# A change to a kernel

A Trainium2 kernel in raw Bass. Each change is traced through the code before it is run; then its result is given, and at the end why.

## The inputs

From the reference program:

~~~python
kernel_name = 'mk_recurrent_d2_jaxref_r8_bc4d9f'
~~~

The reference program's inputs, by name, type and shape:

~~~text
L0_attn_x: float32 [16, 256, 128]
L0_attn_gamma: float32 [128]
L0_attn_w_q: float32 [128, 1024]
L0_attn_w_kv: float32 [128, 2048]
L0_attn_null_kv: float32 [16, 4, 64]
L0_attn_q_scale: float32 [64]
L0_attn_k_scale: float32 [64]
L0_attn_w_out: float32 [1024, 128]
L0_ffn_gate_W: float32 [128, 8]
L0_ffn_gate_b: float32 [8]
L0_ffn_W1: float32 [8, 128, 512]
L0_ffn_b1: float32 [8, 512]
L0_ffn_W2: float32 [8, 512, 128]
L0_ffn_b2: float32 [8, 128]
L1_attn_Wq: float32 [128, 128]
L1_attn_Wk: float32 [128, 128]
L1_attn_Wv: float32 [128, 128]
L1_attn_Wfc: float32 [128, 128]
L1_attn_bfc: float32 [128]
L1_attn_gamma: float32 [128]
L1_attn_beta: float32 [128]
L1_ffn_Wg: float32 [128, 8]
L1_ffn_W1: float32 [8, 128, 512]
L1_ffn_b1: float32 [8, 512]
L1_ffn_W2: float32 [8, 512, 128]
L1_ffn_b2: float32 [8, 128]
~~~

## The kernel

This version passes the check below. Parts that the changes do not touch are left out, as marked.

~~~python
import concourse.bass as bass
from concourse import mybir
from contextlib import ExitStack
F32, I32 = mybir.dt.float32, mybir.dt.int32
ACT, ALU, AX = mybir.ActivationFunctionType, mybir.AluOpType, mybir.AxisListType
NB, N, D = 16, 256, 128
P = 128
T = NB * N
NT = T // P
H, DH = 16, 64
HC = H // 2
NNULL = 2
E, DFF = 8, 512
FC = DFF // P
# ... lines 15 to 23 left out
PERIOD = ((4, 11), (4, 27))
# ... lines 25 to 35 left out
EPS = 1e-5
# ... lines 37 to 40 left out
ROW = D + 1
# ... lines 42 to 45 left out
C_ID, C_TRI, C_NB, C_M1, C_W8, C_RS, C_THR, C_JJ = 0, 128, 256, 320, 576, 584, 840, 841
C_END = C_JJ + (NBLK1 + 1)
NPAIR = H // 2
NU, NQ = 12, 8
# ... lines 50 to 63 left out
    if isinstance(b, int) and b >= FB + 2:
        extra = {(1, 1): ("xt", "wt"), (3, 1): ("lg", "fold")}.get((g, part))
    return ring_uses(g, part, more) + ([(extra[b == FB + 2], max(b - FB - 3, 0), 0)] if extra else [])
# ... lines 67 to 73 stand in the diff
for _b in range(NB):
    for _u in step_order(_b):
        RING_AT[_b, _u] = RING_START + len(RING_AT)
RING_ALL = RING_START + len(RING_AT)
UNITS = [(0, 0), (0, 1), (0, 2), (0, 3), (1, 0), (1, 1), (1, 2), (1, 3), (0, 4), (0, 5), (1, 4), (1, 5)]
def block_kernel(nc, a):
# ... lines 80 to 85 left out
    with ctx:
# ... lines 87 to 90 left out
        bank = [ctx.enter_context(nc.psum_tensor(f"bank{i}", [P, 512], F32)) for i in range(8)]
        RING, SBANK, TBANK, MISC, OB = bank[0:2], bank[2:4], bank[4:6], bank[6], bank[7]
        const = sb("const", [P, C_END])
        ident, tri = const[:, C_ID:C_ID + P], const[:, C_TRI:C_TRI + P]
        nbias = const[:, C_NB:C_NB + 64]
        mask1 = const[:, C_M1:C_M1 + 256]
        ones = sb("ones", [P, P])
        fill = sb("fill", [P, FILL])
        pidx = sb("pidx", [P, 1])
        XN = sb("XN", [P, NT, ROW])
        RA = sb("RA", [P, NT * D])
        RS_ = sb("RS_", [P, NT, D])
        small = sb("small", [P, 640])
        qscale, gamma0, gamma1, beta1 = (small[:, i:i + 1] for i in range(4))
        kscale = small[:, 4:5]
        gateb = small[:, 8:16]
        wn = small[:, 16:48]
        bfc = small[:, 48:176]
        MV = small[:, 176:240].rearrange("p (n s) -> p n s", s=2)
        VE, RSTD, T1, T2 = (small[:, 240 + 32 * i:272 + 32 * i] for i in range(4))
        G1W, G2W = small[:, 368:400], small[:, 400:432]
        MSK = small[:, 336:432]
        ST6 = small[:, 432:624].rearrange("p (n s) -> p n s", s=6)
        gw1, gw0 = small[:, 624:632], small[:, 632:640]
# ... lines 115 to 123 left out
        raw = take(2 * 4 * 512).rearrange("p (t n) -> p t n", t=2)
        sq = take(2 * 512).rearrange("p (i n) -> p i n", i=2)
        spare = take(1600)
        qT = take(2 * HC * N).rearrange("p (i c n) -> p i c n", i=2, c=HC)
        kT = take(2 * HC * N).rearrange("p (i c n) -> p i c n", i=2, c=HC)
        alibi = take(H * N).rearrange("p (h n) -> p h n", h=H)
        wqkv = take(3 * H * DH)
# ... lines 131 to 136 left out
        nvw = take(D, 2 * H)
# ... lines 138 to 140 left out
        xa = take(2 * N).rearrange("p (i n) -> p i n", i=2)
        ss = take(64).rearrange("p (t n) -> p t n", t=2)
        rn = take(64).rearrange("p (t n) -> p t n", t=2)
        nw1, nw2, c15, mhalf = take(64), take(64), take(64), take(8)
        xh = take(64).rearrange("p (t n) -> p t n", t=2)
        nkT = take(2 * H)
# ... lines 147 to 158 left out
        XN2 = [buf.rearrange("p (t n) -> p t n", n=D)[:, i] for buf in
               (Vt[:, 1].rearrange("p t n -> p (t n)"), OT1[:, :, :].rearrange("p c n -> p (c n)")) for i in range(NT // 2)]
        pre = rB[:, :, :].rearrange("p c n -> p (c n)")[:, 0:10 * NT].rearrange("p (i j n) -> p i j n", i=5, j=2)
        nkp = rB[:, :, :].rearrange("p c n -> p (c n)")[0:2 * H, 512:640]
        VE2, RSTD2, T3, T4, NMR2 = (pre[:, i] for i in range(5))
# ... lines 164 to 187 left out
        FX, UX, CGX, HALF = take(E + 1), take(E + 1), take(E + 1), take(2 * E)
        FIRST, STEPS = take(2 * (E + 1)), take(2 * (E + 1))
        CMP, RSJ = take(NBLK1 * (E + 1)), take(NBLK1)
# ... lines 191 to 200 left out
        SROWS = take(NSMALL * ROW).rearrange("p (k d) -> p k d", k=NSMALL)
# ... lines 202 to 217 left out
        FFNB = (FFN0, FFN1)
# ... lines 219 to 225 left out
        rowtab = (rowtab0, rowtab1)
        TAB = (TAB0, [FX, UX, CGX, HALF, UNI, FIRST, STEPS, CMP, RSJ])
        OWN = (RA[:, SIZES[5] + SIZES[6] + 4 * D:SIZES[5] + SIZES[6] + 4 * D + NOWN[0] * ROW].rearrange("p (k d) -> p k d", d=ROW), YROWS1)
# ... lines 229 to 244 stand in the diff
                self.eng, self.s, self.n = eng, s, 0
            def __call__(self, ins):
                ins.then_inc(self.s, 1)
# ... lines 248 to 251 left out
        def ring_use(b, use):
            if isinstance(b, int):
                return RING_FIRST.index(use) if b == -1 else RING_AT[b, use]
            return b * RING_STEP + RING_START + step_order(b).index(use)
# ... lines 256 to 265 left out
        def rsqrt(eng, link, out, x, t1, t2, seed=True, rounds=3):
            if seed:
                link(eng.tensor_scalar(t1.bitcast(I32), x.bitcast(I32), 1, None, ALU.logical_shift_right))
                link(eng.tensor_scalar(out.bitcast(I32), t1.bitcast(I32), -1.0, RSQRT_MAGIC, ALU.mult, ALU.add))
                link(eng.tensor_scalar(t2, x, -0.5, None, ALU.mult))
            for _ in range(rounds):
                link(eng.tensor_tensor(t1, out, t2, ALU.mult))
                link(eng.tensor_tensor(t1, t1, out, ALU.mult))
                link(eng.scalar_tensor_tensor(out=out, in0=t1, scalar=1.5, in1=out, op0=ALU.add, op1=ALU.mult))
# ... lines 275 to 291 left out
        def norm_twice(v, link, src, i0, n, stats=True):
            if stats:
                for i in range(i0, i0 + n):
                    ins = v.bn_stats(ST6[:, i], src[:, i])
                link(ins)
            for i in range(i0, i0 + n):
                ins = v.bn_aggr(MV[:, i], ST6[:, i])
            link(ins)
            s = slice(i0, i0 + n)
            v.tensor_scalar(VE2[:, 0, s], MV[:, s, 1], EPS, None, ALU.add)
            link(v.tensor_scalar(VE2[:, 1, s], MV[:, s, 1], 1.0 + EPS, EPS * EPS, ALU.mult, ALU.add))
            rsqrt(v, link, RSTD2[:, :, s], VE2[:, :, s], T3[:, :, s], T4[:, :, s])
            v.scalar_tensor_tensor(out=NMR2[:, :, s], in0=MV[:, s, 0].unsqueeze(1).to_broadcast([P, 2, n]), scalar=-1.0,
                                   in1=RSTD2[:, :, s], op0=ALU.mult, op1=ALU.mult).then_inc(S["stats_ready"], 1)
        def first_norm(act, i0, n, stats):
            act.wait_ge(S["stats_ready"], stats)
            for i in range(i0, i0 + n):
                act.activation(XN[:, i, 0:D], RS_[:, i], ACT.Identity, bias=NMR2[:, 0, i:i + 1], scale=RSTD2[:, 0, i:i + 1])\
                   .then_inc(S["xn_ready"], 1)
# ... lines 311 to 315 left out
        def second_norm(v, i0, n, stats):
            v.wait_ge(S["stats_ready"], stats)
            for i in range(i0, i0 + n):
                v.tensor_scalar(XN2[i], RS_[:, i], MV[:, i, 0:1], RSTD2[:, 1, i:i + 1], ALU.subtract, ALU.mult)\
                 .then_inc(S["xn2_ready"], 1)
        def normalise_tiles(act, src, dst, i0, n, stats, done):
            act.wait_ge(S["stats_ready"], stats)
            for i in range(i0, i0 + n):
                act.activation(dst[:, i], src[:, i], ACT.Identity, bias=NMR[:, i:i + 1], scale=RSTD[:, i:i + 1])\
                   .then_inc(done, 1)
# ... lines 326 to 342 left out
            v.tensor_copy(et(TOT0), te(total[:, 0:256]).rearrange("p t e -> p e t")).then_inc(S["rank_evac"], 1)
# ... lines 344 to 350 left out
        def blocks(v, link, layer, held, nthr, parts=(0, 1)):
            FX, UX, CGX, HALF, UNI, _, _, CMP, _ = TAB[layer]
            cm = CMP[:, 0:E * nthr].rearrange("p (e k) -> p e k", e=E)
            half = HALF.rearrange("p (e k) -> p e k", k=2)
# ... lines 355 to 370 left out
        def owners(v, link, layer):
            FX, _, CGX, _, _, _, _, _, RSJ = TAB[layer]
# ... lines 373 to 379 left out
            v.tensor_scalar(owner[:, 0:n], RSJ[0:1, 0:n], -1.0, float(E - 1), ALU.add, ALU.min).then_inc(S["owner_ready"], 1)
            v.wait_ge(S["owner_ready"], layer + 1)
        def tables(v, link, layer, parts=(0, 1, 2)):
            FX, UX, CGX, _, _, FIRST, STEPS, _, RSJ = TAB[layer]
# ... lines 384 to 420 left out
                v.tensor_copy(slots[:, 0, :], KM0).then_inc(S["slots_ready"], 1)
# ... lines 422 to 466 left out
            v.tensor_copy(RUN, ahead[:, :, n]).then_inc(S["rank_evac"], 1)
# ... lines 468 to 472 left out
            v.tensor_scalar(slots[:, 1, t0:t0 + n], VAL[:, t0:t0 + n, 1], -1.0, None, ALU.mult).then_inc(S["slots_ready"], 1)
# ... lines 474 to 554 left out
        def ffn_sync(sp, layer, nblk, base, scattered, first_rows=None):
# ... lines 556 to 631 left out
        def ffn_tensor(pe, layer, nblk, base, counts, between=None):
            XT, HB, YB = bank[0:2], HBANKS[layer], bank[6:8]
            wb, _, xb, hT, xbT, _, _ = FFNB[layer]
# ... lines 635 to 716 left out
        def ffn_vector(v, layer, nblk, base, counts, flat=2 * NBUF, behind=None, between=None):
            XT, YB = bank[0:2], bank[6:8]
            _, b2b, xb, _, xbT, _, _ = FFNB[layer]
# ... lines 720 to 769 left out
            assert room[0] <= SIZES[1] + SIZES[2]
            return spare[:, room[0] - n:room[0]]
# ... lines 772 to 777 stand in the diff
        set_tiles = lambda m: slice(2 * SETS[m][0], 2 * SETS[m][-1] + 2)
        GROUPS = [(0, 1), (2, 3), (4, 5), (6, 7), (8, 9), (10,)]
# ... lines 780 to 784 left out
        def _(sp):
            def load_x(h):
                s = slice(*XPART[h:h + 2])
# ... lines 788 to 796 stand in the diff
                sp.dma_start(qscale[64 * h:64 * h + 64], a["L0_attn_q_scale"].unsqueeze(1)).then_inc(S["scales_in"], 16)
                sp.dma_start(kscale[64 * h:64 * h + 64], a["L0_attn_k_scale"].unsqueeze(1)).then_inc(S["scales_in"], 16)
            load_x(2)
            sp.dma_start(gateb, a["L0_ffn_gate_b"].unsqueeze(0).to_broadcast([P, E])).then_inc(S["gate_in"], 16)
            sp.dma_start(gw0, a["L0_ffn_gate_W"]).then_inc(S["gate_in"], 16)
            sp.dma_start(nvT, a["nvT"]).then_inc(S["w_in"], 16)
            sp.dma_start(wo0, a["L0_attn_w_out"].rearrange("(c p) n -> p c n", p=P)).then_inc(S["w_in"], 16)
            sp.dma_start(alibi, a["alibi"]).then_inc(S["alibi_in"], 16)
            sp.wait_ge(S["zero_done"], 2)
# ... lines 806 to 848 left out
                next_xa(FB, FB % 2)
                spread(FB)
# ... lines 851 to 862 stand in the diff
                if b - FB < len(SETS):
                    load_set(b - FB)
# ... lines 865 to 868 left out
            sp.wait_ge(S["comb_evac"], NB)
            sp.wait_ge(S["o_scaled"], (NB - 1) * 4)
            sp.dma_start(rdd, cT[2 * H:3 * H, :]).then_inc(S["recip_out"], 16)
            sp.wait_ge(S["recip_out"], NB * 16)
            for i in range(2):
                half = slice(i * NPAIR // 2, (i + 1) * NPAIR // 2)
# ... lines 875 to 892 left out
        def _(pool):
# ... lines 894 to 896 left out
            pool.memset(ones[:, :], 1.0).then_inc(S["ones_ready"], 1)
            pool.memset(mhalf, -0.5).then_inc(S["c15_ready"], 1)
            pool.memset(c15, 1.5).then_inc(S["c15_ready"], 1)
            pool.wait_ge(S["c15_ready"], 2)
            def squares(a_, use, slots=range(NQ)):
                for i in slots:
                    t, k = UNITS[i]
                    pool.wait_ge(S["ring_evac"], use(i) + 1)
                    if i >= 2:
# ... lines 906 to 916 stand in the diff
                        n += 1
                        pool.wait_ge(S["newton"], a_ * 12 + n)
                for t in range(2):
                    for k in range(4):
                        pool.tensor_tensor(raw[:, t, 512 * k:512 * k + 512].rearrange("p (h d) -> p h d", d=DH),
                                           raw[:, t, 512 * k:512 * k + 512].rearrange("p (h d) -> p h d", d=DH),
# ... lines 923 to 934 stand in the diff
                if not last:
                    pool.wait_ge(S["recip_in"], (b + 1) * 32)
                for i in range(4):
                    if last and i % 2 == 0:
                        pool.wait_ge(S[f"recip_half{i // 2}"], 32)
                    pool.wait_ge(S["o_evac"], b * 4 + (i + 1))
                    o = OT[p][:, 2 * i:2 * i + 2]
                    pool.tensor_tensor(o, o, rB[:, 2 * i:2 * i + 2], ALU.mult).then_inc(S["o_scaled"], 1)
# ... lines 943 to 960 left out
                pool.tensor_tensor(NMR[:, s], T1[:, s], RSTD[:, s], ALU.mult).then_inc(S["stats_ready"], 1)
# ... lines 962 to 999 left out
                    scatter_rows(pool, 0, 0, tiles[:n], "scattered")
# ... lines 1001 to 1034 left out
            norm_root(len(SETS) - 1)
# ... lines 1036 to 1039 left out
            last_rows()
            pool.wait_ge(S["filled"], 16 * (1 + NFILL))
            ffn_send(pool, 1, NBLK1, NBLK0)
# ... lines 1043 to 1049 stand in the diff
                    mm = pe.transpose(TBANK[g % 2][:, P * i:P * i + P], XN2[4 * g + i], ident)
                mm.then_inc(S["tok2_T"], 1)
            def logits(g):
                pe.wait_ge(S["gate_in"], 32)
                pe.wait_ge(S["tok2_evac"], g + 1)
                x = RA[:, 512 * g:512 * g + 512] if g else xa[:, :, :].rearrange("p i n -> p (i n)")
                for i in range(4):
                    mm = pe.matmul(OB[:, E * (4 * g + i):E * (4 * g + i + 1)], x[:, P * i:P * i + P], gw0, start=True, stop=True)
                mm.then_inc(S["logits_full"], 1)
# ... lines 1059 to 1062 left out
            def ranks1(g, out):
                t0, n = group_tiles(g)
                within, _, totals = rank_parts(g, out)
# ... lines 1066 to 1071 left out
                pe.matmul(totals[:, 1:n + 1], ones[:, :], M, start=True, stop=True).then_inc(S["rank_full"], 1)
            def turn1(m, out):
                t0, n = first_tile(m), 2 * len(SETS[m])
                pe.wait_ge(S["xn_ready"], NT + t0 + n)
                for i in range(n):
                    mm = pe.transpose(out[:, P * i:P * i + P], XN[:, t0 + i, 0:D], ident)
# ... lines 1078 to 1088 stand in the diff
                if not isinstance(n, int) or n >= 2:
                    pe.wait_ge(S["ring_evac"], n - 1)
                if use[0] == "unit":
                    t, k = UNITS[use[1]]
                    mm = pe.matmul(RING[bnk][:, :], xa[:, p, t * P:(t + 1) * P], wqkv[:, 512 * k:512 * k + 512],
                                   start=True, stop=True)
                elif use[0] == "wt":
                    pe.wait_ge(S["l1w_ready"], 1)
# ... lines 1097 to 1114 left out
            def scores(p, c):
                for t in range(2):
                    n = P * (t + 1)
                    for k in range(2):
                        r = 64 * k
                        mm = pe.matmul(SBANK[k][:, P * t:P * t + n], qT[r:r + 64, p, c, t * P:(t + 1) * P],
                                       kT[r:r + 64, p, c, 0:n], start=True, stop=True)
                mm.then_inc(S["s_full"], 1)
            def null_scores(p):
                for t in range(2):
                    mm = pe.matmul(MISC[:, 32 * t:32 * t + 32], xa[:, p, t * P:(t + 1) * P], wn, start=True, stop=True)
                mm.then_inc(S["sn_full"], 1)
# ... lines 1127 to 1152 left out
                pe.sem_inc(S["comb_seen"], 1)
# ... lines 1154 to 1182 left out
            def step(b, p, i, more=2, before=True, flushed=False):
# ... lines 1184 to 1189 left out
                for c in range(NPAIR):
# ... lines 1191 to 1221 left out
                    first = null_at(b) + 1 if before else NPAIR
                    if c >= first:
# ... lines 1224 to 1226 left out
                        if c == NPAIR - 1 and first > 4:
                            project(b - 1, 1 - p, 3)
                    ring(c, 1)
                    if g is not None and c == 2:
                        pe.wait_ge(S["comb_evac"], b)
                        pe.wait_ge(S["y_evac"], b - 1)
                        ranks1(g, MISC)
            def finish(b, p):
# ... lines 1235 to 1287 stand in the diff
            with pe.Fori(0, (FB - 1) // 2) as i:
                step(i * 2 + 2, 0, i + 1)
                step(i * 2 + 3, 1, i + 1)
            finish(FB, FB % 2)
            pe.wait_ge(S["comb_evac"], FB + 1)
            pe.wait_ge(S["o_evac"], 4 * (FB + 1))
            pe.wait_ge(S["ring_evac"], ring_use(FB, ("unit", NU - 1, 1)) + 1)
# ... lines 1295 to 1344 left out
            def turn_last(m):
                turn1(m, RT).then_inc(S["tok_T"], 1)
# ... lines 1347 to 1353 stand in the diff
            pe.wait_ge(S["o_evac"], 4 * NB)
            turn_last(8)
# ... lines 1356 to 1399 left out
            for n, q in enumerate(BYPE):
                pe.wait_ge(S["diag_ready"], n + 1)
                pe.wait_ge(S[f"y1_in{q}"], 32)
                for t in range(4):
                    for k in range(2):
                        mm = pe.matmul(MIXB[q][:, t * D:(t + 1) * D], DG[:, n, t, k], GA[:, k, 4 * q + t], start=(k == 0), stop=(k == 1))
# ... lines 1406 to 1411 stand in the diff
                w = wqkv[:, 512 * k:512 * k + 512]
# ... lines 1413 to 1421 stand in the diff
            def logits1(m, src):
                t0, n = first_tile(m), 2 * len(SETS[m])
                return act.activation(LG[:, E * t0:E * (t0 + n)], src[:, 0:E * n], ACT.Copy)
            def ring_out(use, n_use, bnk, p):
                act.wait_ge(S["ring_full"], n_use + 1)
                src = RING[bnk]
                kind, n = use[0], use[1]
                if kind == "unit":
                    t, k = UNITS[n]
                    dst = raw[:, t, 512 * k:512 * k + 512] if k < 4 else Vt[:, p, t, 512 * (k - 4):512 * (k - 3)]
# ... lines 1432 to 1448 left out
            def probs(b, p, c, k):
                act.wait_ge(S["ttr_done"], b * 16 + (2 * c + k + 1))
                h = 2 * c + k
                for t in range(2):
                    w = SPb[:, c % 2, 384 * k + P * t:384 * k + P * t + P * (t + 1)]
                    ins = act.activation(w, w, ACT.Exp, bias=nm[:, p, 16 * t + h:16 * t + h + 1], scale=-1.0,
# ... lines 1455 to 1459 left out
            def out_evac(b, p, i):
                act.wait_ge(S["o_full"], b * 4 + (i + 1))
# ... lines 1462 to 1468 stand in the diff
                        ring_out(use, ring_use(b, use), ring_bank(b, use), (p + use[2]) % 2)
                for c in range(NPAIR):
# ... lines 1471 to 1486 left out
                    if c == 4 and x1:
                        second_layer_norm(x1 - 1)
# ... lines 1489 to 1506 stand in the diff
            step(0, 0, before=False, first=(1, 2, 3, 4))
            step(1, 1, first=(0, 1, 2))
# ... lines 1509 to 1530 left out
            def turned1(b):
# ... lines 1532 to 1550 left out
            def last_copy():
                t0, n = group_tiles(5)
                for i in range(n):
                    act.activation(XNC[:, i, 0:D], xr[:, t0 + i], ACT.Identity, bias=NMR[:, t0 + i:t0 + i + 1],
                                   scale=RSTD[:, t0 + i:t0 + i + 1]).then_inc(S["copied"], 1)
# ... lines 1556 to 1600 left out
        @block.vector
        def _(v):
            link = Chain(v, S["dve_step"])
            def sums(a_, i):
                t, k = UNITS[i]
                v.wait_ge(S["sq_done"], a_ * NQ + (i + 1))
                v.tensor_reduce(ss[:, t, 8 * k:8 * k + 8], sq[:, i % 2].rearrange("p (h d) -> p h d", d=DH),
                                AX.X, ALU.add).then_inc(S["ss_done"], 1)
            def seeds(a_):
                x, y, half = (m[:, :, :].rearrange("p t n -> p (t n)") for m in (ss, rn, xh))
                v.wait_ge(S["ss_done"], (a_ + 1) * NQ)
                v.tensor_scalar(x, x, 1e-24, None, ALU.max).then_inc(S["seed_step"], 1)
                v.wait_ge(S["seed_step"], a_ * 2 + 1)
                v.tensor_scalar(half, x, -0.5, None, ALU.mult)
                v.tensor_scalar(y.bitcast(I32), x.bitcast(I32), 1, None, ALU.logical_shift_right)\
                 .then_inc(S["seed_step"], 1)
                v.wait_ge(S["seed_step"], a_ * 2 + 2)
                v.tensor_scalar(y.bitcast(I32), y.bitcast(I32), -1.0, RSQRT_MAGIC,
                                ALU.mult, ALU.add).then_inc(S["seed_done"], 1)
            R = 2 * H
# ... lines 1621 to 1631 stand in the diff
                link(v.tensor_tensor(nk2, nkp, nkp, ALU.mult))
                link(v.tensor_reduce(VE[0:R, 0:1], nk2, AX.X, ALU.add))
# ... lines 1634 to 1665 stand in the diff
                link(v.tensor_tensor(T2, RSTD2[:, 0], VE2[:, 1], ALU.mult))
                link(v.tensor_tensor(T2, T2, RSTD2[:, 1], ALU.mult))
                v.tensor_tensor(te(LOG0), te(OB[:, 0:256]), T2.unsqueeze(2).to_broadcast([P, NT, E]), ALU.mult)\
                 .then_inc(S["lg_read"], 1)
                v.wait_ge(S["lg_read"], 1)
                link(v.tensor_tensor(te(LOG0), te(LOG0), gateb.unsqueeze(1).to_broadcast([P, NT, E]), ALU.add))
            def null_scores(b, p):
                v.wait_ge(S["sn_full"], b + 1)
                v.wait_ge(S["newton"], b * 12 + 12)
                for t in range(2):
                    ins = v.tensor_tensor(snr[:, 32 * t:32 * t + 32].rearrange("p (h n) -> p h n", n=2),
                                          MISC[:, 32 * t:32 * t + 32].rearrange("p (h n) -> p h n", n=2),
                                          rn[:, t, 0:H].unsqueeze(2).to_broadcast([P, H, 2]), ALU.mult)
                ins.then_inc(S["sn_step"], 1)
                v.wait_ge(S["sn_step"], b * 3 + 1)
                v.scalar_tensor_tensor(out=nsn[:, p], in0=snr, scalar=-1.0, in1=nbias, op0=ALU.mult,
                                       op1=ALU.subtract).then_inc(S["sn_step"], 1)
                v.wait_ge(S["sn_step"], b * 3 + 2)
                v.tensor_reduce(nmn[:, p], nsn[:, p].rearrange("p (h n) -> p h n", n=2), AX.X, ALU.min).then_inc(S["sn_step"], 1)
                v.wait_ge(S["sn_step"], b * 3 + 3)
# ... lines 1686 to 1700 left out
                    v.tensor_copy(PTb[:, c % 2, 384 * k:384 * k + 384], TBANK[k][:, 0:384]).then_inc(S["pt_evac"], 1)
# ... lines 1702 to 1705 left out
            def denominators(b, p):
# ... lines 1707 to 1712 left out
                v.reciprocal(comb[:, :, 2 * H:3 * H], dsum.rearrange("p (t h) -> p t h", t=2)).then_inc(S["rd1_done"], 1)
                v.wait_ge(S["rd1_done"], b + 1)
                for t in range(2):
                    ins = v.tensor_tensor(comb[:, t, 0:2 * H].rearrange("p (h n) -> p h n", n=2),
                                          pn[:, 32 * t:32 * t + 32].rearrange("p (h n) -> p h n", n=2),
                                          comb[:, t, 2 * H:3 * H].unsqueeze(2).to_broadcast([P, H, 2]), ALU.mult)
                ins.then_inc(S["comb_ready"], 1)
            def comb_out(b):
# ... lines 1721 to 1727 stand in the diff
                v.tensor_scalar(wturn[:, 3], wv1, T2[:, 0:1], None, ALU.subtract).then_inc(S["l1w_ready"], 1)
            def yT_out(b, p):
                v.wait_ge(S["y_full"], b + 1)
                v.tensor_scalar(OT[p][:, 0, :], MISC[:, 0:N], 0.5, None, ALU.mult).then_inc(S["yT_evac"], 1)
            def y_back(b):
                v.wait_ge(S["y_turned"], b + 1)
                v.tensor_copy(RS_[:, bass.ds(b * 2, 2), :].rearrange("p t d -> p (t d)"), MISC[:, N:2 * N]).then_inc(S["y_evac"], 1)
# ... lines 1735 to 1737 left out
            def norm_rows(m):
                i0, n = first_tile(m), 2 * len(SETS[m])
# ... lines 1740 to 1746 left out
            def step(b, p, more=2, routing=False, before=True, flushed=False, x1=None):
                for c in range(NPAIR):
# ... lines 1749 to 1800 left out
                    if x1 and b + 1 in RANK_STEP and c > 3:
                        if c == 4:
                            v.wait_ge(S["ring_evac"], ring_use(b, ("lg", b - FB - 3, 0)) + 1)
                        mask_part(v, link, RANK_STEP[b + 1], c - 4)
                    if c == NPAIR - 1:
                        denominators(b, p)
# ... lines 1807 to 1827 stand in the diff
            for b in range(FB + 1):
                step(b, b % 2, routing=b == 0, before=b > 0)
# ... lines 1830 to 1963 left out
                v.tensor_tensor(OF[:, 1, sl], OF[:, 1, sl], GA[:, 0, sl], ALU.mult).then_inc(S["mixed_in"], 1)
# ... lines 1965 to 2010 left out
    nkp = np.zeros((2 * H, P), np.float32)
    nvT = np.zeros((P, HC, 2 * H), np.float32)
    for h in range(H):
        half = slice(DH * (h % 2), DH * (h % 2) + DH)
# ... lines 2015 to 2018 left out
        w2 = np.asarray(inputs[f'L{l}_ffn_W2']).reshape(E, FC, P, D).transpose(0, 2, 1, 3).reshape(E, P, DFF)
# ... lines 2020 to 2032 left out
~~~

## The check

Each version is built for the chip and then run in the instruction-level simulator with its race detector on. The run must end, and the outputs must be finite and agree with the reference within bounds. A version can fail by a data race, a semaphore race, a deadlock, NaN or inf, wrong values, a read of memory that it has not written, or a refusal by the build. The simulator fills memory that was never written with NaN and refuses most reads of bytes that still belong to an earlier tile. The race detector takes semaphore waits and drains, with what follows from them, as order. Queue order serves between TensorE's matmuls and transposes, except in the row-tile case below; on another engine it does not order a compute instruction's write after an earlier compute instruction's read, whatever the distance. It also counts as data races, when nothing orders them, two engines on one PSUM bank and 32-partition quadrant, reads included; two matmuls from different row tiles of one tiling mode into one bank and quadrant; and two Pool instructions in which different Q7 cores both read or both write the same 16 partitions, the cores being counted from each operand's start partition. A wait on an engine's compute instruction covers its earlier compute instructions. Most reads of SBUF or PSUM bytes last written under another tensor's name are refused, padding included.

## Change 1, to the kernel above

~~~diff
--- before.py
+++ after.py
@@ -67,7 +67,8 @@
 def step_order(b):
     return [u for g in range(NPAIR) for part in (0, 1) for u in step_uses(b, g, part)]
 RING_FIRST = [("unit", u, 0) for u in range(NU)] + [("qk", 0, 0)] + \
-             [use for i in range(1, 8) for use in (("qk", i, 0), ("unit", i - 1, 1))] + [("unit", 7, 1)]
+             [use for i in range(1, 5) for use in (("qk", i, 0), ("unit", i - 1, 1))] + \
+             [("qk", i, 0) for i in range(5, 8)] + [("unit", i, 1) for i in range(4, 8)]
 RING_START = len(RING_FIRST)
 RING_STEP = len(step_order(0))
 RING_AT = {}
@@ -229,16 +230,16 @@
         th = RA[:, SIZES[5] + SIZES[6]:SIZES[5] + SIZES[6] + 4 * D].rearrange("p (i n) -> p i n", i=2)
         LG0 = OT1[:, :, :].rearrange("p c n -> p (c n)")
         S = {n: sem(n) for n in (
-            "const_in", "x_in0", "x_in1", "x_in2", "gate_in", "gate1_in", "gamma_in", "wq_in", "wkv_in", "wq_scaled", "wkv_scaled", "nkp_in", "alibi_in", "lg_read", "nv_full", "nv_evac", "scales_in", "w_in", "zero_done", "xe_zero", "ones_ready", "c15_ready", "dve_step",
+            "const_in", "ident_in", "wk_in", "wv_in", "wv_scaled", "xn2_late", "x_in0", "x_in1", "x_in2", "gate_in", "gamma_in", "wq_in", "wq_scaled", "wk_scaled", "nkp_in", "alibi_in", "lg_read", "null_full", "null_evac", "sq_act", "late_seeds", "late_roots", "scales_in", "w_in", "zero_done", "xe_zero", "ones_ready", "c15_ready", "dve_step",
             "stats_ready", "xn_ready", "xn2_ready", "tok_T", "tok_evac", "tok2_T", "tok2_evac", "logits_full", "lg_evac", "mask_ready",
-            "rank_full", "rank_evac", "scale_ready", "nk_ready", "nk_full", "nk_evac", "wqT_full", "wqT_evac", "wn_full", "wn_evac", "owner_ready", "slots_ready", "scattered",
-            "xa_in0", "xa_in1", "ring_full", "ring_evac", "sq_done", "ss_done", "seed_done", "newton", "qn_done", "seed_step", "pn_scaled",
+            "rank_full", "rank_evac", "scale_ready", "nk_ready", "wqT_evac", "owner_ready", "slots_ready", "scattered",
+            "xa_in0", "xa_in1", "ring_full", "ring_evac", "sq_done", "ss_done", "seed_done", "newton", "qn_done", "seed_step",
             "sn_full", "s_full", "scores_seen", "ttr_done", "sn_step", "exp_done", "nsub_done", "pn_done", "den_step", "pt_full",
-            "pt_evac", "comb_ready", "comb_seen", "sp_seen", "comb_full", "comb_evac", "recip_out", "recip_in", "o_full", "o_evac", "o_scaled",
+            "pt_evac", "comb_ready", "comb_seen", "comb_full", "comb_evac", "recip_out", "recip_in", "o_full", "o_evac", "o_scaled",
             "y_full", "y_evac", "yT_evac", "y_turned",
             *[f"rows_in{q}" for q in range(NBUF)], *[f"w_in{q}" for q in range(NBUF)], "xT_full", "xT_evac", "h_full", "gelu_done",
             "ye_full", "ye_evac", "send_seen", *[f"sent{q}" for q in range(NPLACES)], "ids_ready", "filled", "x1_in0", "x1_in1", "tanh_done", "y_ready", "gated", "rows_known", "root_step",
-            *[f"y1_in{q}" for q in range(8)], "second_scaled", "first", "tables_ready", "turned1", "mixed", "silu_done", "mixed_in", "l1w_in", "l1w_ready", "z1_full", "z1_evac", "v1_full", "v1_evac", "s1_full", "ttr1_done", "exp1_done", "pt1_full",
+            *[f"y1_in{q}" for q in range(8)], "second_scaled", "first", "tables_ready", "mixed", "silu_done", "mixed_in", "l1w_ready", "z1_full", "z1_evac", "v1_full", "v1_evac", "s1_full", "ttr1_done", "exp1_done", "pt1_full",
             "pt1_evac", "o1_full", "rd1_done", "rd_layer1", "o1_done", "attn1_done", "copied", "pads_ready", "first3", "copy_ids", "recip_half0", "recip_half1", "gate_exp", "single_rows", "norm_kept", "diag_ready", "mixed_sums", "out_ready", "out_done", "wexp")}
         class Chain:
             def __init__(self, eng, s):
@@ -772,6 +773,9 @@
         M1_0, RANK0, INC0, ROWS0, CNT0, PZ0, KM0 = (behind_tables(n) for n in (256, 256, 256, 256, 64, NT, NT))
         LOG0, EQ0, TOT0, MX0 = LG0[:, 0:256], LG0[:, 256:512], LG0[:, 512:768], LG0[:, 768:768 + NT]
         xr = RA[:, :].rearrange("p (t d) -> p t d", d=D)
+        FIRST_SQ = [qkT[:, 1].rearrange("p c n -> p (c n)")[:, 512 * i:512 * i + 512] for qkT in (qT, kT) for i in range(4)]
+        XN2_DVE, XN2_ACT = (0, 4, 5), (1, 2, 3, 6, 7)
+        SQ_POOL, SQ_ACT = (0, 2, 4), (1, 3, 5, 6, 7)
         XPART = (0, 4, 16, NT)
         SETS = [(0, 1), (2, 3), (4, 5), (6, 7)] + [(b,) for b in range(8, NB - 2)] + [(NB - 2, NB - 1)]
         first_tile = lambda m: 2 * SETS[m][0]
@@ -788,9 +792,11 @@
                 sp.dma_start(RS_[:, s], x_v[:, s]).then_inc(S[f"x_in{h}"], 16)
             load_x(0)
             sp.dma_start(gamma0, a["L0_attn_gamma"].unsqueeze(1)).then_inc(S["gamma_in"], 16)
-            sp.dma_start(const[:, :], a["const"]).then_inc(S["const_in"], 16)
+            sp.dma_start(ident, a["const"][:, C_ID:C_ID + P]).then_inc(S["ident_in"], 16)
             sp.dma_start(wqkv[:, 0:H * DH], a["L0_attn_w_q"]).then_inc(S["wq_in"], 16)
-            sp.dma_start(wqkv[:, H * DH:3 * H * DH], a["L0_attn_w_kv"]).then_inc(S["wkv_in"], 16)
+            sp.dma_start(wqkv[:, H * DH:2 * H * DH], a["L0_attn_w_kv"][:, 0:H * DH]).then_inc(S["wk_in"], 16)
+            sp.dma_start(wqkv[:, 2 * H * DH:3 * H * DH], a["L0_attn_w_kv"][:, H * DH:2 * H * DH]).then_inc(S["wv_in"], 16)
+            sp.dma_start(const[:, C_ID + P:C_END], a["const"][:, C_ID + P:C_END]).then_inc(S["const_in"], 16)
             sp.dma_start(nkp, a["nkp"]).then_inc(S["nkp_in"], 16)
             load_x(1)
             for h in range(2):
@@ -851,12 +857,12 @@
             ffn_sync(sp, 0, NBLK0, 0, 16 * NT, attention_between)
             all_sent(sp, 0)
             load_set(0)
-            sp.dma_start(gamma1, a["L1_attn_gamma"].unsqueeze(1)).then_inc(S["l1w_in"], 16)
-            sp.dma_start(beta1, a["L1_attn_beta"].unsqueeze(1)).then_inc(S["l1w_in"], 16)
-            sp.dma_start(bfc, a["L1_attn_bfc"].unsqueeze(0).to_broadcast([P, D])).then_inc(S["l1w_in"], 16)
+            sp.dma_start(gamma1, a["L1_attn_gamma"].unsqueeze(1)).then_inc(S["w_in"], 16)
+            sp.dma_start(beta1, a["L1_attn_beta"].unsqueeze(1)).then_inc(S["w_in"], 16)
+            sp.dma_start(bfc, a["L1_attn_bfc"].unsqueeze(0).to_broadcast([P, D])).then_inc(S["w_in"], 16)
             for w, name in ((wq1, "L1_attn_Wq"), (wk1, "L1_attn_Wk"), (wv1, "L1_attn_Wv"), (wfc, "L1_attn_Wfc")):
-                sp.dma_start(w, a[name]).then_inc(S["l1w_in"], 16)
-            sp.dma_start(gw1, a["L1_ffn_Wg"]).then_inc(S["gate1_in"], 16)
+                sp.dma_start(w, a[name]).then_inc(S["w_in"], 16)
+            sp.dma_start(gw1, a["L1_ffn_Wg"]).then_inc(S["gate_in"], 16)
             for b in range(FB + 1, NB):
                 if b > FB + 1:
                     spread(b - 1)
@@ -906,11 +912,13 @@
                         pool.wait_ge(S["ss_done"], a_ * NQ + (i - 1))
                     r = raw[:, t, 512 * k:512 * k + 512]
                     pool.tensor_tensor(sq[:, i % 2], r, r, ALU.mult).then_inc(S["sq_done"], 1)
-            def normalise(a_):
+            def normalise(a_, newton=True):
                 pool.wait_ge(S["seed_done"], a_ + 1)
                 y, n = rn[:, :, :].rearrange("p t n -> p (t n)"), 0
                 x = xh[:, :, :].rearrange("p t n -> p (t n)")
-                for _ in range(3):
+                if not newton:
+                    pool.wait_ge(S["newton"], (a_ + 1) * 12)
+                for _ in range(3 if newton else 0):
                     for out, i0, i1, op in ((nw1, y, y, ALU.mult), (nw2, nw1, x, ALU.mult),
                                             (nw1, nw2, c15, ALU.add), (y, y, nw1, ALU.mult)):
                         pool.tensor_tensor(out, i0, i1, op).then_inc(S["newton"], 1)
@@ -923,12 +931,30 @@
                                            rn[:, t, 8 * k:8 * k + 8].unsqueeze(2).to_broadcast([P, 8, DH]),
                                            ALU.mult).then_inc(S["qn_done"], 1)
             pool.wait_ge(S["gamma_in"], 16)
-            pool.wait_ge(S["wkv_in"], 16)
-            for k in range(2, 6):
+            pool.wait_ge(S["wk_in"], 16)
+            for k in range(2, 4):
                 w = wqkv[:, 512 * k:512 * k + 512]
-                pool.tensor_tensor(w, w, gamma0.to_broadcast([P, 512]), ALU.mult).then_inc(S["wkv_scaled"], 1)
-            squares(0, lambda i: ring_use(-1, ("unit", i, 0)))
-            normalise(0)
+                pool.tensor_tensor(w, w, gamma0.to_broadcast([P, 512]), ALU.mult).then_inc(S["wk_scaled"], 1)
+            for i in SQ_POOL:
+                t, k = UNITS[i]
+                pool.wait_ge(S["ring_evac"], ring_use(-1, ("unit", i, 0)) + 1)
+                r = raw[:, t, 512 * k:512 * k + 512]
+                pool.tensor_tensor(FIRST_SQ[i], r, r, ALU.mult).then_inc(S["sq_done"], 1)
+            pool.sem_inc(S["sq_done"], NQ - len(SQ_POOL))
+            pool.wait_ge(S["late_seeds"], 1)
+            y, x = RSTD2[:, :, 4:16], T4[:, :, 4:16]
+            w1, w2, w3 = (m[:, 0:24].rearrange("p (k i) -> p k i", k=2) for m in (nw1, nw2, c15))
+            for n in range(3):
+                pool.tensor_tensor(w1, y, y, ALU.mult).then_inc(S["late_roots"], 1)
+                pool.wait_ge(S["late_roots"], 4 * n + 1)
+                pool.tensor_tensor(w2, w1, x, ALU.mult).then_inc(S["late_roots"], 1)
+                pool.wait_ge(S["late_roots"], 4 * n + 2)
+                pool.tensor_tensor(w1, w2, w3, ALU.add).then_inc(S["late_roots"], 1)
+                pool.wait_ge(S["late_roots"], 4 * n + 3)
+                pool.tensor_tensor(y, y, w1, ALU.mult).then_inc(S["late_roots"], 1)
+                if n < 2:
+                    pool.wait_ge(S["late_roots"], 4 * n + 4)
+            normalise(0, newton=False)
             squares(1, lambda i: ring_use(-1, ("unit", i, 1)))
             def scale_out(b, p):
                 last = isinstance(b, int) and b == NB - 1
@@ -1043,7 +1069,10 @@
         @block.tensor
         def _(pe):
             def tokens(g):
-                pe.wait_ge(S["xn2_ready"], 4 * g + 4)
+                if g in XN2_DVE:
+                    pe.wait_ge(S["xn2_ready"], 4 * XN2_DVE.index(g) + 4)
+                else:
+                    pe.wait_ge(S["xn2_late"], 4 * XN2_ACT.index(g) + 4)
                 if g >= 2:
                     pe.wait_ge(S["tok2_evac"], g - 1)
                 for i in range(4):
@@ -1078,11 +1107,11 @@
                 return mm
             def logits1(m, out):
                 t0, n = first_tile(m), 2 * len(SETS[m])
-                pe.wait_ge(S["gate1_in"], 16)
+                pe.wait_ge(S["gate_in"], 16 * 3)
                 for i in range(n):
                     mm = pe.matmul(out[:, E * i:E * i + E], RSf[:, P * (t0 + i):P * (t0 + i + 1)], gw1, start=True, stop=True)
                 return mm
-            pe.wait_ge(S["const_in"], 16)
+            pe.wait_ge(S["ident_in"], 16)
             tokens(0)
             def ring_in(use, bnk, b, p):
                 n = ring_use(b, use)
@@ -1235,53 +1264,64 @@
                 weigh(b, p, NPAIR - 1)
                 turn_comb(b)
             def nulls():
+                pe.wait_ge(S["const_in"], 16)
                 pe.wait_ge(S["w_in"], 16 * 2)
                 pe.wait_ge(S["ones_ready"], 1)
                 pe.matmul(MISC[:, 2 * P:2 * P + 1], tri, ones[:, 0:1], start=True, stop=True)
                 for c in range(HC):
                     mm = pe.matmul(MISC[0:2 * H, P:2 * P], nvT[:, c], wo0[:, c], start=(c == 0), stop=(c == HC - 1))
-                mm.then_inc(S["nv_full"], 1)
+                mm.then_inc(S["null_full"], 1)
                 for c in range(HC):
                     mm = pe.transpose(SBANK[c // 4][:, P * (c % 4):P * (c % 4) + P], wqkv[:, P * c:P * c + P], ident)
-                mm.then_inc(S["wqT_full"], 1)
+                mm.then_inc(S["null_full"], 1)
             def null_keys():
                 pe.wait_ge(S["nk_ready"], 1)
-                pe.wait_ge(S["nv_evac"], 1)
-                pe.transpose(MISC[:, 0:2 * H], nkp, ident[0:2 * H, 0:2 * H]).then_inc(S["nk_full"], 1)
+                pe.wait_ge(S["null_evac"], 1)
+                pe.transpose(MISC[:, 0:2 * H], nkp, ident[0:2 * H, 0:2 * H]).then_inc(S["null_full"], 1)
             def null_weights():
-                pe.wait_ge(S["nk_evac"], 1)
+                pe.wait_ge(S["null_evac"], 2)
                 pe.wait_ge(S["wqT_evac"], 1)
                 for c in range(HC):
                     mm = pe.matmul(MISC[:, 4 * c:4 * c + 4], wqT[:, c], nkT[:, 4 * c:4 * c + 4], start=True, stop=True)
-                mm.then_inc(S["wn_full"], 1)
+                mm.then_inc(S["null_full"], 1)
             pe.wait_ge(S["tok2_evac"], 1)
             for use in RING_FIRST:
                 if use[0] == "unit" and use[2] == 0 and use[1] < 4 or use[1:] in ((8, 0), (9, 0)):
                     k = UNITS[use[1]][1]
-                    pe.wait_ge(S["wq_scaled" if k < 2 else "wkv_scaled"], k % 2 + 1 if k < 2 else k - 1)
+                    pe.wait_ge(S[("wq_scaled", "wk_scaled", "wv_scaled")[k // 2]], k % 2 + 1)
                 if use == ("qk", 0, 0):
                     nulls()
                 ring_in(use, ring_bank(-1, use), -1, use[2])
                 if use[0] == "unit" and use[2] == 1:
                     u = use[1]
-                    if u == NQ - 1:
-                        pe.wait_ge(S["ring_evac"], ring_use(-1, ("qk", NQ - 1, 0)) + 1)
-                        scores(0, 0)
                     if u == 0:
                         logits(0)
-                    if u >= 2:
-                        tokens(u - 1)
-                    if u >= 3:
-                        logits(u - 2)
+                    if u == 1:
+                        tokens(1)
+                    if u == 2:
+                        logits(1)
+                        tokens(2)
+                    if u == 3:
+                        logits(2)
+                        tokens(3)
                     if u == 4:
+                        logits(3)
+                        tokens(4)
+                    if u == 5:
                         null_keys()
-                    if u == 5:
+                        tokens(5)
+                        logits(4)
+                    if u == 6:
                         null_weights()
-                    if u == 6:
-                        pe.wait_ge(S["wn_evac"], 1)
+                        tokens(6)
+                        logits(5)
+                    if u == 7:
+                        pe.wait_ge(S["null_evac"], 3)
                         null_scores(0)
             tokens(7)
             logits(6)
+            pe.wait_ge(S["ring_evac"], ring_use(-1, ("qk", NQ - 1, 0)) + 1)
+            scores(0, 0)
             logits(7)
             step(0, 0, 0, before=False)
             step(1, 1, 0)
@@ -1347,7 +1387,7 @@
             def logits_last(m):
                 pe.wait_ge(S["tok_evac"], m - len(SETS) + 4)
                 logits1(m, RT).then_inc(S["logits_full"], 1)
-            pe.wait_ge(S["l1w_in"], 16 * 7)
+            pe.wait_ge(S["w_in"], 16 * (2 + 7))
             pe.wait_ge(S["ring_evac"], RING_ALL)
             pe.wait_ge(S["pt_evac"], 16 * NB)
             pe.wait_ge(S["comb_evac"], NB)
@@ -1406,6 +1446,8 @@
                 mm.then_inc(S["mixed"], 1)
         @block.scalar
         def _(act):
+            act.wait_ge(S["ones_ready"], 1)
+            act.activation(small[:, 5:6], ones[:, 0:1], ACT.Copy)
             act.wait_ge(S["gamma_in"], 16)
             act.wait_ge(S["wq_in"], 16)
             for k in range(2):
@@ -1413,9 +1455,12 @@
                 act.activation(w, w, ACT.Copy, scale=gamma0).then_inc(S["wq_scaled"], 1)
             def tokens_out(g):
                 act.wait_ge(S["tok2_T"], g + 1)
-                dst = RA[:, 512 * g:512 * g + 512] if g else xa[:, :, :].rearrange("p i n -> p (i n)")
-                act.activation(dst, TBANK[g % 2][:, :], ACT.Copy).then_inc(S["tok2_evac"], 1)
-            tokens_out(0)
+                act.activation(RA[:, 512 * g:512 * g + 512], TBANK[g % 2][:, :], ACT.Copy).then_inc(S["tok2_evac"], 1)
+            def second_norm_late(g):
+                act.wait_ge(S["stats_ready"], 2 if g < 4 else 3)
+                for i in range(4 * g, 4 * g + 4):
+                    act.activation(XN2[i], RS_[:, i], ACT.Identity, bias=NMR2[:, 1, i:i + 1], scale=RSTD2[:, 1, i:i + 1])\
+                       .then_inc(S["xn2_late"], 1)
             def tokens1(m, src):
                 t0, n = first_tile(m), 2 * len(SETS[m])
                 return act.activation(RSf[:, P * t0:P * (t0 + n)], src[:, 0:P * n], ACT.Copy)
@@ -1462,7 +1507,7 @@
                 act.activation(OT[p][:, 2 * i:2 * i + 2], OB[:, :].rearrange("p (c n) -> p c n", c=2), ACT.Copy)\
                    .then_inc(S["o_evac"], 1)
             def second_layer_norm(m):
-                normalise_tiles(act, xr, XN[:, :, 0:D], first_tile(m), 2 * len(SETS[m]), 3 + m, S["xn_ready"])
+                normalise_tiles(act, xr, XN[:, :, 0:D], first_tile(m), 2 * len(SETS[m]), 4 + m, S["xn_ready"])
             def step(b, p, more=2, before=True, x1=None, first=()):
                 def ring(c, part):
                     for use in step_uses(b, c, part):
@@ -1489,18 +1534,28 @@
                     if c in first:
                         first_norm_kept(act, 4 * (c + 5 * b), 4)
             for use in RING_FIRST:
-                if use == ("unit", 4, 0):
-                    first_norm(act, 0, 4, 1)
                 if use == ("qk", 0, 0):
-                    act.wait_ge(S["wqT_full"], 1)
+                    act.wait_ge(S["null_full"], 2)
                     for o in range(2):
                         ins = act.activation(wqT[:, 4 * o:4 * o + 4], SBANK[o][:, :].rearrange("p (c n) -> p c n", c=4),
                                              ACT.Copy)
                     ins.then_inc(S["wqT_evac"], 1)
                     act.wait_ge(S["scale_ready"], 1)
                 ring_out(use, ring_use(-1, use), ring_bank(-1, use), use[2])
-                if use[0] == "unit" and use[2] == 1 and use[1] >= 2:
-                    tokens_out(use[1] - 1)
+                if use == ("unit", NU - 1, 0):
+                    first_norm(act, 0, 4, 1)
+                if use[0] == "unit" and use[2] == 0 and use[1] in SQ_ACT:
+                    t, k = UNITS[use[1]]
+                    act.wait_ge(S["ring_evac"], ring_use(-1, use) + 1)
+                    act.activation(FIRST_SQ[use[1]], raw[:, t, 512 * k:512 * k + 512], ACT.Square).then_inc(S["sq_act"], 1)
+                if use == ("qk", 0, 0):
+                    second_norm_late(1)
+                if use in (("unit", 0, 1), ("unit", 1, 1)):
+                    second_norm_late(use[1] + 2)
+                if use in (("unit", 4, 1), ("unit", 5, 1)):
+                    second_norm_late(use[1] + 2)
+                if use[0] == "unit" and use[2] == 1 and 1 <= use[1] <= 6:
+                    tokens_out(use[1])
             tokens_out(7)
             for k in range(2):
                 probs(0, 0, 0, k)
@@ -1621,11 +1676,31 @@
             v.wait_ge(S["x_in0"], 16)
             norm_twice(v, link, RS_, 0, 4)
             second_norm(v, 0, 4, 1)
-            v.wait_ge(S["scales_in"], 64)
-            link(v.tensor_scalar(T1[:, 0:1], qscale, kscale, 8.0, ALU.mult, ALU.mult))
-            v.tensor_copy(qscale, T1[:, 0:1]).then_inc(S["scale_ready"], 1)
-            v.wait_ge(S["scale_ready"], 1)
-            v.wait_ge(S["x_in1"], 16)
+            v.wait_ge(S["tok2_T"], 1)
+            v.tensor_copy(xa[:, :, :].rearrange("p i n -> p (i n)"), TBANK[0][:, :]).then_inc(S["tok2_evac"], 1)
+            v.wait_ge(S["gamma_in"], 16)
+            v.wait_ge(S["wv_in"], 16)
+            for k in range(4, 6):
+                w = wqkv[:, 512 * k:512 * k + 512]
+                v.tensor_scalar(w, w, gamma0, None, ALU.mult).then_inc(S["wv_scaled"], 1)
+            def late_variances(i0, n):
+                for i in range(i0, i0 + n):
+                    ins = v.bn_aggr(MV[:, i], ST6[:, i])
+                link(ins)
+                s = slice(i0, i0 + n)
+                v.tensor_scalar(VE2[:, 0, s], MV[:, s, 1], EPS, None, ALU.add)
+                link(v.tensor_scalar(VE2[:, 1, s], MV[:, s, 1], 1.0 + EPS, EPS * EPS, ALU.mult, ALU.add))
+                rsqrt(v, link, RSTD2[:, :, s], VE2[:, :, s], T3[:, :, s], T4[:, :, s], rounds=0)
+                v.sem_inc(S["late_seeds"], 1)
+            def late_shift(i0, n):
+                s = slice(i0, i0 + n)
+                v.scalar_tensor_tensor(out=NMR2[:, :, s], in0=MV[:, s, 0].unsqueeze(1).to_broadcast([P, 2, n]), scalar=-1.0,
+                                       in1=RSTD2[:, :, s], op0=ALU.mult, op1=ALU.mult).then_inc(S["stats_ready"], 1)
+            def scales():
+                v.wait_ge(S["scales_in"], 64)
+                link(v.tensor_scalar(T1[:, 0:1], qscale, kscale, 8.0, ALU.mult, ALU.mult))
+                v.tensor_copy(qscale, T1[:, 0:1]).then_inc(S["scale_ready"], 1)
+                v.wait_ge(S["scale_ready"], 1)
             def null_norm():
                 v.wait_ge(S["nkp_in"], 16)
                 nk2 = PTb[0:R, 0, 0:P]
@@ -1634,32 +1709,53 @@
                 link(v.tensor_scalar(VE[0:R, 0:1], VE[0:R, 0:1], 1e-24, None, ALU.max))
                 rsqrt(v, link, RSTD[0:R, 0:1], VE[0:R, 0:1], T1[0:R, 0:1], T2[0:R, 0:1])
                 v.tensor_scalar(nkp, nkp, RSTD[0:R, 0:1], None, ALU.mult).then_inc(S["nk_ready"], 1)
+            v.wait_ge(S["x_in1"], 16)
             for i in range(4, 16):
-                v.bn_stats(ST6[:, i], RS_[:, i])
+                ins = v.bn_stats(ST6[:, i], RS_[:, i])
+            link(ins)
+            late_variances(4, 12)
+            for i in range(NQ):
+                t, k = UNITS[i]
+                if i in SQ_POOL:
+                    v.wait_ge(S["sq_done"], SQ_POOL.index(i) + 1)
+                else:
+                    v.wait_ge(S["sq_act"], SQ_ACT.index(i) + 1)
+                v.tensor_reduce(ss[:, t, 8 * k:8 * k + 8], FIRST_SQ[i].rearrange("p (h d) -> p h d", d=DH),
+                                AX.X, ALU.add).then_inc(S["ss_done"], 1)
+            seeds(0)
+            v.wait_ge(S["seed_done"], 1)
+            y, half, t1 = (m[:, :, :].rearrange("p t n -> p (t n)") for m in (rn, xh, ss))
+            for i in range(3):
+                link(v.tensor_tensor(t1, y, half, ALU.mult))
+                link(v.tensor_tensor(t1, t1, y, ALU.mult))
+                ins = v.scalar_tensor_tensor(out=y, in0=t1, scalar=1.5, in1=y, op0=ALU.add, op1=ALU.mult)
+                if i < 2:
+                    link(ins)
+            ins.then_inc(S["newton"], 12)
+            v.wait_ge(S["late_roots"], 12)
+            late_shift(4, 12)
+            scales()
+            v.wait_ge(S["x_in2"], 16)
+            for j in range(16, NT):
+                ins = v.bn_stats(ST6[:, j], RS_[:, j])
+            link(ins)
+            norm_twice(v, link, RS_, 16, NT - 16, False)
+            second_norm(v, 16, 4, 3)
+            second_norm(v, 20, 4, 3)
             null_norm()
-            for i in range(NQ):
-                sums(0, i)
-                if i >= 2:
-                    if i == 2:
-                        v.wait_ge(S["x_in2"], 16)
-                    for j in range(3 * i + 10, min(3 * i + 13, NT)):
-                        ins = v.bn_stats(ST6[:, j], RS_[:, j])
-            seeds(0)
-            link(ins)
-            norm_twice(v, link, RS_, 4, NT - 4, False)
-            second_norm(v, 4, 4, 2)
             for kept, x in ((G1W, RSTD2), (G2W, NMR2)):
                 v.tensor_copy(kept, x[:, 0]).then_inc(S["norm_kept"], 1)
-            v.wait_ge(S["nv_full"], 1)
+            v.wait_ge(S["null_full"], 1)
             link(v.tensor_copy(pidx[:, :], MISC[:, 2 * P:2 * P + 1]))
             def token_ids():
                 return v.tensor_scalar(XN[:, :, D].bitcast(I32), const[:, C_JJ:C_JJ + NT], float(P), pidx[:, :], ALU.mult, ALU.add)
             token_ids()
-            v.tensor_copy(nvw, MISC[0:R, P:2 * P]).then_inc(S["nv_evac"], 1)
-            second_norm(v, 8, 8, 2)
+            v.tensor_copy(nvw, MISC[0:R, P:2 * P]).then_inc(S["null_evac"], 1)
+            sums(1, 0)
+            sums(1, 1)
             def null_evac():
-                v.wait_ge(S["nk_full"], 1)
-                v.tensor_scalar(nkT, MISC[:, 0:R], qscale, None, ALU.mult).then_inc(S["nk_evac"], 1)
+                v.wait_ge(S["null_full"], 3)
+                v.tensor_scalar(nkT, MISC[:, 0:R], qscale, None, ALU.mult).then_inc(S["null_evac"], 1)
             def first_logits():
                 v.wait_ge(S["logits_full"], NT // 4)
                 v.wait_ge(S["gate_in"], 32)
@@ -1721,7 +1817,7 @@
                 v.wait_ge(S["comb_full"], b + 1)
                 v.tensor_copy(cT, MISC[0:3 * H, 0:N]).then_inc(S["comb_evac"], 1)
             def fold_weights():
-                v.wait_ge(S["l1w_in"], 16 * 7)
+                v.wait_ge(S["w_in"], 16 * (2 + 7))
                 link(v.tensor_reduce(T2[:, 0:1], wv1, AX.X, ALU.add))
                 link(v.tensor_scalar(T2[:, 0:1], T2[:, 0:1], 1.0 / D, None, ALU.mult))
                 v.tensor_copy(wturn[:, 4], beta1.to_broadcast([P, D]))
@@ -1807,21 +1903,15 @@
                         if before:
                             yT_out(b - 1, 1 - p)
             SUMS = {2: (0,), 3: (1,), 4: (2, 3), 5: (4, 5), 6: (6, 7)}
-            sums(1, 0)
-            second_norm(v, 16, 4, 2)
-            sums(1, 1)
+            sums(1, 2)
+            sums(1, 3)
             null_evac()
-            second_norm(v, 20, 4, 2)
-            sums(1, 2)
-            second_norm(v, 24, 4, 2)
-            sums(1, 3)
-            v.wait_ge(S["wn_full"], 1)
-            v.tensor_copy(wn, MISC[:, 0:R]).then_inc(S["wn_evac"], 1)
-            second_norm(v, 28, 4, 2)
-            for i in range(4, NQ):
-                if i == 6:
-                    null_scores(0, 0)
+            sums(1, 4)
+            v.wait_ge(S["null_full"], 4)
+            v.tensor_copy(wn, MISC[:, 0:R]).then_inc(S["null_evac"], 1)
+            for i in range(5, NQ):
                 sums(1, i)
+            null_scores(0, 0)
             seeds(1)
             v.wait_ge(S["alibi_in"], 16)
             rows_max(0, 0, 0)
~~~

### Trace

1. Hunks in order.
- RING_FIRST: qk 5..7 now precede unit(4..7,1).
- Semaphore list: 14 names out, 11 in; null, weight and gate counters merged.
- FIRST_SQ over qT[:,1] and kT[:,1]; XN2 and square splits by engine.
- SP: const and w_kv loads split; layer 1 loads count on w_in and gate_in.
- Pool: wk scaling, three squares, `sem_inc(sq_done, 5)`, late roots in nw1/nw2/c15, normalise without Newton.
- PE: tokens by two counters, new interleaving, null_full/null_evac.
- Act: dummy write to small[:,5], five squares, late XN2, stats wait 4+m.
- DVE: xa copy, wv scaling, late variances, Newton on ss/rn/xh, reordered sums and null work.

2. Ring length. Before: 12+1+14+1 = 28. After: 12+1+8+3+4 = 28, so RING_START stands. New indices are qk0=12, qk1=13, unit(0,1)=14, ..., qk4=19, unit(3,1)=20, qk5..7=21..23, unit(4..7,1)=24..27. ring_bank and the qk body are left out; the moves put every qk read at least as early relative to the raw overwrite as before. Closed.

3. Merged null counters. PE increments null_full at the nv product (1), wq transposes (2), null_keys (3) and null_weights (4). DVE waits 1, 3, 4 and Act waits 2. DVE increments null_evac after nvw (1), nkT (2) and wn (3); PE waits 1, 2, 3. All producers of each counter sit on one engine. MISC is rewritten only after those waits, so the bank is not shared in flight.

4. w_in: nulls waits 32 and the first two loads give 32. Seven further loads come after layer 0's FFN; waits use 16*9 = 144. gate_in goes 32 then 48. Can a late load meet an early wait? The late ones are issued after all_sent, far behind those consumers. Closed.

5. Const and weights. tokens(0) needs only ident: ident_in. tri is behind const_in in nulls; C_JJ is read after null_full 1, itself behind const_in; nbias comes later. Unit k=2,3 waits wk_scaled 1,2, and k=4,5 waits wv_scaled 1,2. small[:,5] is used by no printed view, and ones is behind ones_ready.

6. Stats. stats_ready is 1 (tiles 0..3), 2 by late_shift (4..15), 3 by norm_twice (16..31). The old second-layer base 3+m becomes 4+m. second_norm_late waits 2 for g<4, else 3. Its bias NMR2[:,1] is -mean*rstd, with scale rstd, equal to the DVE form.

7. Late roots. DVE runs rsqrt with rounds=0; each op is linked, so late_seeds is raised after T4 = -0.5x and the seed are complete. Pool views: 2*12 = 24 elements against 24 of nw1, nw2, c15. y*y, times -0.5x, plus 1.5, times y; waits after steps 1..11 and DVE waits 12. c15 was waited for by Pool itself. Meanwhile DVE touches neither RSTD2 nor T4 until that wait. The next nw1 write, in normalise(1), is behind seed_done 2, which DVE issues after late_roots 12.

8. First squares. Units 0,2,4 on Pool, 1,3,5,6,7 on Act. DVE waits sq_done 1,2,3 and sq_act 1..5. Act waits its own ring_evac before squaring. Who else holds qT[:,1]/kT[:,1]? qk(.,1) evacuations follow normalise(1), which follows seed_done 2, after the DVE reads. normalise(0) overwrites raw only after seed_done 1 and newton 12, both after every square was reduced. Closed for memory, subject to the next step.

9. `pool.sem_inc(S["sq_done"], NQ - len(SQ_POOL))` adds 5, making 8, so sums(1,0) waits 9 correctly. Could the 5 land while unit 4's square is in flight and meet `sq_done >= 3`? The Trainium skill's PSUM page warns that an increment on a sequencer-only instruction is no completion signal. How sem_inc lowers is not printed. The check states that a wait on an engine's compute instruction covers its earlier compute ones; counted as a Pool instruction in order, the values run 1,2,3,8. This stays the main residual risk.

10. Newton on DVE. seeds(0) leaves x in ss, y in rn, half in xh. `wait seed_done 1` precedes reuse of ss as t1. Three rounds are linked; the last adds 12. normalise(0) waits 12; normalise(1) waits 12+n from 13. null_scores(0) waits 12. The next write of ss, sums(1,0), is behind the links of scales() and norm_twice. The hardware summary speaks of increments of 1 for compute; the Trainium skill does not say that the builder refuses 12.

11. PE token trips. tokens(1) at u=1 waits xn2_late 4, given at qk0. tokens(2) waits 8 and tok2_evac 1, protecting TBANK[0] from the DVE read. logits(1) at u=2 waits evac 2, given after unit(1,1). tokens(3): late 12, evac 2. u=4: logits(3) evac 4; tokens(4) xn2_ready 8. u=5: tokens(5) ready 12, logits(4) evac 5. u=6: tokens(6) late 16, from Act after unit(4,1); logits(5) evac 6. End: tokens(7) late 20, logits(6) evac 7, logits(7) evac 8. Each Act evacuation needs a tok2_T already issued. No cycle.

12. Null trips against DVE. DVE does sums(1,0..3), whose units end at index 20, before null_full 3 from u=5. PE reaches u=5 needing ring_evac 24, with nk_ready 1 and null_evac 1, both issued before any sum of block 1. Then sums(1,4) needs unit(4,1), evacuated before u=6's wait matters; wn gives null_evac 3 for u=7. null_scores(0) on DVE sits after the loop and before seeds(1) rewrites rn, with sn_step waits between. Earlier, Act at qk0 needs scale_ready, which depends on squares from units only. No cycle.

13. Overwrites of rB and XN2. Act's last NMR2 read is second_norm_late(7); PE waits xn2_late 20 before step 0, and the reciprocal DMA into rB hangs on comb_evac behind step 0. Vt[:,1] is written by units 8 up, after tokens(3). LOG0 on OT1 follows logits_full 8.

14. The printed counts and waits agree everywhere traced. No certain fault is found. The riskiest new access is DVE's read of FIRST_SQ[4], closed by `sq_done >= 3` if the bulk increment keeps Pool's order. The forecast is a pass, with a race there as the main alternative.

Verdict before the run: it passes the check (chance of passing: 73 in 100).

### Result

The version failed with a semaphore race.

~~~text
SemaphoreRace: Pool (I-2146) increments semaphore 151:sq_done from 3 to 8 and is not ordered after DVE (I-11885)'s wait for it >= 1, which can be met by Pool (I-2141) (incremented it to 1) and also by this update: on hardware the wait may pass after either.
~~~

## Trying a fix

Step 9 names this fault: I-2146 is `pool.sem_inc(S["sq_done"], NQ - len(SQ_POOL))`, 3 to 8; I-2141 is unit 0's square; I-11885 is DVE's first `sq_done` wait. The bulk increment must follow DVE's three waits; `normalise(0, newton=False)` already waits for `seed_done` 1, issued after them.

~~~diff
--- before.py
+++ after.py
@@ -941,5 +941,4 @@
                 r = raw[:, t, 512 * k:512 * k + 512]
                 pool.tensor_tensor(FIRST_SQ[i], r, r, ALU.mult).then_inc(S["sq_done"], 1)
-            pool.sem_inc(S["sq_done"], NQ - len(SQ_POOL))
             pool.wait_ge(S["late_seeds"], 1)
             y, x = RSTD2[:, :, 4:16], T4[:, :, 4:16]
@@ -956,4 +955,5 @@
                     pool.wait_ge(S["late_roots"], 4 * n + 4)
             normalise(0, newton=False)
+            pool.sem_inc(S["sq_done"], NQ - len(SQ_POOL))
             squares(1, lambda i: ring_use(-1, ("unit", i, 1)))
             def scale_out(b, p):
~~~

Pool reaches the bulk increment only after `seed_done` 1, which DVE raises after its waits for `sq_done` 1, 2 and 3, so none of them can be met by it. The count is still 8 before `squares(1, ...)`, and `sums(1, 0)` still waits for 9. No wait needs the 5 earlier, so no deadlock is added. What remains is a second fault hidden by the first, likely in left-out `stats_ready` counts or reused buffers. Chance of passing: 77 in 100.

The patched version passed the check.

The run confirms that the update placed after `normalise(0, newton=False)` clears the race and that no second fault shows in the simulator; no chip ran the patched version. It cures the fault without a new wait or a lost part of the change. "Step 9 names this fault" overstates: that step asked about `sq_done >= 3` alone. "The bulk increment must follow DVE's three waits" is stricter than the rule: an update ordered after the increments of the three squares would also be safe. The forecast's second fault in left-out lines was a guess, and none appeared.

## Why change 1 failed

A wait for at least a count tolerates a later increment if that increment is ordered after the wait, or after the increments that the wait counted. It races when neither holds and the wait can also be met by that increment. The message applies this rule to a standalone update.

The squares at units 2 and 4 pass by the second case: each increment is attached to a Pool compute instruction, and so follows the increments counted before it. The bulk update is attached to no square, and the check does not take its place in Pool's queue as following their completion. Before the change `squares(0, ...)` raised the counter once per square, and no bulk update existed.

The Trainium skill's PSUM page says that a sequencer-only increment can fire while earlier engine work is in flight. If `sem_inc` lowers so, DVE could reduce an unfinished `FIRST_SQ` on a chip. Its lowering is not printed, so harm is plausible but unsettled.

The trace in hindsight. Step 9 quoted the faulty line and cited the page's warning, then leaned on "counted as a Pool instruction in order, the values run 1,2,3,8", though it kept this as "the main residual risk". It used the rule that a wait covers an instruction's earlier ones, which speaks of a wait on an engine's compute instruction, for an increment that may signal no completion.

It also asked only about `sq_done >= 3`, not about all three waits. A simulated run in which the values do come in that order is still refused, because one observed order is not an enforced one.

The printed code showed what was missing: the loop over `SQ_POOL` waits only on `ring_evac`, and nothing stands between the last square and the `sem_inc`. The next Pool wait, `late_seeds`, comes after it, and DVE raises that before its first `sq_done` wait, so even placing the update behind it would not have ordered it. The first later wait that does is Pool's own for `late_roots` 1: it waits on a Pool compute instruction, so it covers the three squares before it, and an update behind it would follow the increments that DVE's waits count. The patched version puts the update further on, behind the wait for `seed_done` inside `normalise`, which orders it after DVE's three waits as well.

Step 14 did name a race there as the main alternative. The ring length of 28 in step 2 and the 14 names out against 11 in of step 1 hold.

To carry over. When a change adds a standalone increment to a semaphore, for instance a bulk one that preserves old counts, check every wait on that semaphore that does not count it: the update must be ordered after each wait it could meet, or after the increments which that wait counts, and its place in the queue must not be taken as completion of the compute instructions before it.
